# A change to a kernel

A Trainium2 kernel in raw Bass. Each change is traced through the code before it is run; then its result is given, and at the end why.

## The inputs

The reference program's inputs, by name, type and shape:

~~~text
x: float32 [4096, 128]
adj: float32 [4096, 4096]
L0_gnn_h0: float32 [4096, 128]
L0_gnn_a: float32 [256, 1]
L0_gnn_temp: float32 [5]
L0_ffn_W_in: float32 [128, 644]
L0_ffn_conv_w: float32 [384, 4]
L0_ffn_conv_b: float32 [384]
L0_ffn_dt_bias: float32 [4]
L0_ffn_A_log: float32 [4]
L0_ffn_D: float32 [4]
L0_ffn_norm_w: float32 [256]
L0_ffn_W_out: float32 [256, 128]
L0_ffn_W_lin: float32 [128, 128]
L0_ffn_b_lin: float32 [128]
~~~

## The kernel

This version passes the check below. Parts that the changes do not touch are left out, as marked.

~~~python
from contextlib import ExitStack
import numpy as np
import concourse.bass as bass
from concourse import mybir
F32 = mybir.dt.float32
F32R = mybir.dt.float32r
BF16 = mybir.dt.bfloat16
I8 = mybir.dt.int8
ALU = mybir.AluOpType
ACT = mybir.ActivationFunctionType
AX_X = mybir.AxisListType.X
P = 128
# ... lines 13 to 19 left out
def gnn_ffn_kernel(nc, x, adj, h0, a, temp, W_in, conv_w, conv_b, dt_bias, A_log, D, norm_w, W_out, W_lin, b_lin, out):
    N, F = x.shape
    NT = N // P
    IT = 4
    NG = NT // IT
    JB = 8
    NB = NT // JB
    BLOCKS = IT * NB
    JH = NT // BLOCKS
# ... lines 29 to 32 left out
    assert F == P and NG % 2 == 0
# ... lines 34 to 37 left out
    adj_v = adj.rearrange("(g i p) j -> g p i j", i=IT, p=P)
    f1_dram = nc.dram_tensor("f1_tiles", (NT, P), F32, kind="Internal").ap()
    code_dram = nc.dram_tensor("edge_codes", (NT, P, NT * P), I8, kind="Internal").ap()
    with ExitStack() as ctx:
# ... lines 42 to 51 left out
        adj_in, Y2_0 = shared("adj_in", [P, 4, IT, JH * P], F32, [("Y2_0", [P, JB, 2, 2, F], F32R)])
        edges, Y2_2a = shared("edges", [P, EDGE_SLOTS, IT, P], BF16, [("Y2_2a", [P, JB, 2, F], F32R)])
        code0 = sb("code0", [P, IT, NT * P], I8)
        code1, Y2_3 = shared("code1", [P, IT, NT * P], I8, [("Y2_3", [P, JB, 2, 2, F], F32R)])
        code = [code0, code1]
# ... lines 57 to 125 left out
        NH = dt_bias.shape[0]
        HD = DI // NH
# ... lines 128 to 163 left out
        after = edge_space.take(P)
# ... lines 165 to 176 left out
        junk = y_space.take(DI)
        sum2 = y_space.take(2 * F)
        tiny = rows_space.take(16, 8)
        horner = rows_space.take(3, NH, 6)
        ps = [psum(f"ps{i}", [P, 512]) for i in range(4)]
        accA = [psum(f"accA{i}", [P, 512]) for i in range(2)]
        accC = [psum(f"accC{i}", [P, 512]) for i in range(2)]
        names = """x_in0 x_in1 x_in2 x_in3 small_in temp_in const_ready stats_done rstd_done norm_done norm_late dots_done xT_done xT_copied
            f1col_done sums_done negf_ready fmax_done spread_done shift_done bias_ready ycol_hi ycol_done yA_prod yA_hi yA_done yC_prod yC_hi yC_done roww_done featsum_done colw_done f1_done f1_copied f1_out f1_laid ysum_done colmean_done coef_done
            a1_ready adj_in0 adj_in1 adj_in2 adj_in3 signed tr_done coded maskA_ready maskC_ready mm_done acc_read summed
            spilled scaled_done feat_done pch vch codes_in0 codes_in1 codes_in2 codes_in3 y2_prod y2_prod_pool y2_hi y2_done
            rowx_in0 rowx_in1 base_done x1_done x1b_done stored0 stored1 w_in w_ready w_turned w_copied w_mult w_done
            ln_done rstd2 xn2_ready p_xT p_in p_cum p_g p_s p_y p_yT p_o xT_ready xl_ready in_read
            zt_ready nv_ready ew_ready dt_ready dam_ready conv_pre ctan_ready conv_ready halo_done gate_done
            mix_ready xdt_ready  ps_ready y_read yg_ready st_done skip_ready yT_ready ssq_ready rs_ready
            exp_done out_done zcopy cT_ready bl_ready last_feat w_joined""".split()
        S = {n: sem(n) for n in names}
        block = ctx.enter_context(nc.Block())
        R1 = NG * BLOCKS
        LEAD = 2
        SLOTS = 4
        STAGES = 5
        def wait(eng, name, value):
            if not isinstance(value, int) or value > 0:
                eng.wait_ge(S[name], value)
        def code_count(n, k, b):
            return (n - b - k * NB) + 16 if not isinstance(n, int) else (n - b - k * NB) // NB // SLOTS * 16 + 16
        def schedule(eng, slot):
            def fixed(s_):
                slot(s_, s_ % SLOTS, s_ < NT, s_ + 1 < NT, [0 <= s_ - d < NT for d in range(1, STAGES + 1)])
            for s_ in range(2 * SLOTS):
                fixed(s_)
            with eng.Fori(0, NT // SLOTS - 3) as u:
                for k in range(SLOTS):
                    slot(u * SLOTS + (k + 2 * SLOTS), k, True, True, [True] * STAGES)
            for s_ in range(NT - SLOTS, NT):
                fixed(s_)
        LAST = NT - 1
        spare = code0[:, 0:3].rearrange("p i j -> p (i j)").bitcast(F32)
        zdt_last, ztan_last = spare[:, 0:DI + NH], spare[:, DI + NH:2 * DI + NH]
        conv_last, gate_t_last = (spare[:, 1024 + i * CB * P:1024 + (i + 1) * CB * P].rearrange("p (c w) -> p c w", c=CB) for i in range(2))
        wmix_last = spare[:, 2048:2048 + NH * P].rearrange("p (h w) -> p h w", h=NH)
        def in_banks(c):
            return (accA[0], accC[0]) if isinstance(c, int) and c >= NT - 2 else (ps[2], ps[3])
        def in_buffers(c):
            if isinstance(c, int) and c == LAST:
                return zdt_last, ztan_last, conv_last, gate_t_last
            return zdt, ztan, conv, gate_t
        def mix_of(c):
            return wmix_last if isinstance(c, int) and c == LAST else wmix
        def x_turned(c):
            return accC[1][:, 3 * P:4 * P] if isinstance(c, int) and c == LAST else ps[0][:, 0:P]
        def y_turned(c):
            if isinstance(c, int) and c >= NT - 4:
                return (ps[1] if c == LAST else accC[1])[:, 0:DI]
            return ps[3][:, 0:DI]
        def g_place(c):
            return accA[1][:, 0:P] if isinstance(c, int) and c >= NT - 3 else ps[1][:, 0:P]
        def out_place(c):
            if isinstance(c, int) and c >= NT - 4:
                return (ps[1] if c == LAST else accC[1])[:, DI:DI + F]
            return ps[1][:, P:P + F]
        XCH = 4
        TPC = NT // XCH
        def series(z):
            root = np.sqrt(z)
            return np.where(z > 1e-8, 2 * np.arctanh(root) / np.maximum(root, 1e-9), 2 + 2 * z / 3)
        top = 1.0 / 9.0
        points = top / 2 * (1 - np.cos(np.pi * (np.arange(64) + 0.5) / 64))
# ... lines 246 to 252 stand in the diff
        @block.sync
        def _(sp):
            def load_x(k):
                sp.dma_start(xn[:, k * TPC:(k + 1) * TPC, :], x_v[:, k * TPC:(k + 1) * TPC, :]).then_inc(S[f"x_in{k}"], 16)
            load_x(0)
            load_x(1)
            sp.dma_start(a2_row, a[F:2 * F].rearrange("f o -> o f").broadcast_to([P, F])).then_inc(S["small_in"], 16)
            sp.dma_start(a_col[:], a[0:F]).then_inc(S["small_in"], 16)
            load_x(2)
            load_x(3)
            def load_adj(G, h, wait=True):
                row = sp.snap(G) if not isinstance(G, int) else G
                if wait:
# ... lines 266 to 275 stand in the diff
            for h in range(4, BLOCKS):
                if h == F1_AT:
                    sp.wait_ge(S["f1_copied"], 8)
                    sp.dma_start(f1_dram.rearrange("(o t) i -> o (t i)", o=1), f1_rows[0:1, :]).then_inc(S["f1_out"], 16)
                if h == F1_AT + 1:
                    sp.wait_ge(S["f1_out"], 16)
                    sp.dma_start(f1_tiles, f1_dram).then_inc(S["f1_laid"], 16)
# ... lines 283 to 296 stand in the diff
                    taken = sp.snap((T - SLOTS + 1) * NB + R1) if not isinstance(T, int) else (T - SLOTS + 1) * NB + R1 + (2 if T == SLOTS else 0)
# ... lines 298 to 310 stand in the diff
            sp.dma_start(w_zdt[:, DI:DI + NH], W_in[:, zw:zw + NH]).then_inc(S["w_in"], 16)
            sp.dma_start(w_xbc, W_in[:, DI:zw]).then_inc(S["w_in"], 16)
            sp.dma_start(w_out, W_out.rearrange("(k p) n -> p k n", p=P)).then_inc(S["w_in"], 16)
            sp.dma_start(w_lin, W_lin).then_inc(S["w_in"], 16)
            sp.dma_start(conv_wt, conv_w.rearrange("(k p) n -> p k n", p=P)).then_inc(S["w_in"], 16)
            sp.dma_start(conv_bt, conv_b.rearrange("(k p) -> p k", p=P), allow_slow_non_contiguous=True).then_inc(S["w_in"], 16)
            sp.dma_start(normw, norm_w.rearrange("(k p) -> p k", p=P), allow_slow_non_contiguous=True).then_inc(S["w_in"], 16)
            for dst, src, n in ((b_row, b_lin, P), (dt_b, dt_bias, NH), (a_row, A_log, NH)):
                sp.dma_start(dst, src.rearrange("(o c) -> o c", o=1).broadcast_to([P, n])).then_inc(S["w_in"], 16)
            heads_of = D.rearrange("(k h) -> h k", h=P // HD)
            for h in range(P // HD):
                sp.dma_start(d_col[h * HD:(h + 1) * HD], heads_of[h:h + 1].broadcast_to([HD, KB]),
                             allow_slow_non_contiguous=True).then_inc(S["w_in"], 16)
            def load_rows(T, k):
                row = sp.snap(T) if not isinstance(T, int) else T
                wait(sp, "base_done", T - 1)
                sp.dma_start(x_in[:, k], xt_v[bass.ds(row, 1)].rearrange("i p j -> (i p) j")).then_inc(S[f"rowx_in{k}"], 16)
                sp.dma_start(h0_in[:, k], h0_v[bass.ds(row, 1)].rearrange("i p j -> (i p) j")).then_inc(S[f"rowx_in{k}"], 16)
            def store(T, k):
# ... lines 330 to 336 stand in the diff
                if not isinstance(s_, int) or s_ + SLOTS - 1 < NT:
                    load_codes(s_ + (SLOTS - 1), (k + SLOTS - 1) % SLOTS)
                if then:
                    load_rows(s_ + 1, (k + 1) % 2)
                if ok[4]:
                    store(s_ - 5, (k - 1) % 2)
            schedule(nc.sync, slot)
            for c in range(NT - 5, NT):
                store(c, c % 2)
            sp.wait_ge(S["stored0"], 8 * NT)
            sp.wait_ge(S["stored1"], 8 * NT)
        @block.gpsimd
        def _(pool):
            g = nc.gpsimd
            chain = [0]
            def link(ins):
                chain[0] += 1
                ins.then_inc(S["pch"], 1)
                pool.wait_ge(S["pch"], chain[0])
            def step_to(ins):
                chain[0] += 1
                ins.then_inc(S["pch"], 1)
            def end_chain():
                g.sem_clear(S["pch"])
                chain[0] = 0
            g.memset(consts[:, 0], -0.5)
            g.memset(consts[:, 1], -1.0)
            g.memset(consts[:, 2], EPS)
            g.memset(consts[:, 3], EPS * DI)
            g.memset(ones[:], 1.0)
            g.memset(acc_s[:, :, :, F + 1:XC], 0.0)
            g.memset(ident2[:], 0.0)
            link(g.memset(ident[:], 0.0))
            g.affine_select(out=ident2[:], in_=ident2[:], compare_op=ALU.not_equal, fill=1.0, base=0,
                            pattern=[[-1, P]], channel_multiplier=1)
            g.affine_select(out=ident[:], in_=ident[:], compare_op=ALU.not_equal, fill=1.0, base=0,
                            pattern=[[-1, P]], channel_multiplier=1).then_inc(S["const_ready"], 1)
            for k in range(XCH):
                mine = slice(k * TPC, (k + 1) * TPC)
                pool.wait_ge(S["stats_done"], k + 1)
                link(g.tensor_scalar(rstd[:, mine], mv[:, mine, 1], EPS, None, ALU.add))
                if k < XCH - 1:
                    g.tensor_scalar(shift_mean[:, mine], mv[:, mine, 0], -1.0, None, ALU.mult)
                    link(g.tensor_tensor(rstd[:, mine], rstd[:, mine], consts[:, 0, mine], ALU.pow))
                    g.tensor_tensor(shift_mean[:, mine], shift_mean[:, mine], rstd[:, mine], ALU.mult).then_inc(S["rstd_done"], 1)
                else:
                    g.tensor_tensor(rstd[:, mine], rstd[:, mine], consts[:, 0, mine], ALU.pow).then_inc(S["rstd_done"], 1)
            end_chain()
            def y_product(q, side, prod):
                if q == 1 or q == 2:
                    pool.wait_ge(S["f1_done"], q * 4)
                if q == 3:
                    pool.wait_ge(S["yA_done" if side == 0 else "yC_done"], 1)
                g.tensor_tensor(y_first(q, side), xn[:, q * JB:(q + 1) * JB, :],
                                colw[:, side, q * JB:(q + 1) * JB, 0:1].broadcast_to([P, JB, F]), ALU.mult).then_inc(S[prod], 1)
            def y_low_c(q):
                pool.wait_ge(S["yC_hi"], q + 1)
                g.tensor_tensor(Y[:, q * JB:(q + 1) * JB, 1, 1, 0:F], y_first(q, 1),
                                Y[:, q * JB:(q + 1) * JB, 1, 0, 0:F].bitcast(F32), ALU.subtract).then_inc(S["yC_done"], 1)
            pool.wait_ge(S["colw_done"], 1)
            for q in range(NB):
                y_product(q, 0, "yA_prod")
                y_product(q, 1, "yC_prod")
                if q >= 1:
                    y_low_c(q - 1)
            y_low_c(NB - 1)
            pool.wait_ge(S["coef_done"], 1)
            link(g.tensor_scalar(coef[:, 0:5], grow[:, 0:5], 1.0, None, ALU.add))
            link(g.tensor_tensor(coef[:, 0:5], coef[:, 0:5], consts[:, 1, 0:5], ALU.pow))
# ... lines 406 to 412 left out
            def features(T, k):
                row = g.snap(T) if not isinstance(T, int) else T
# ... lines 415 to 417 left out
                link(g.tensor_copy(small[:, 0:2], roww[:, bass.ds(row, 1), :].rearrange("p a b -> p (a b)")))
# ... lines 419 to 433 left out
                link(g.tensor_copy(row_out[:, bass.ds(row, 1), :].rearrange("p a b -> p (a b)"), small[:, 2:6]))
                end_chain()
                g.sem_inc(S["scaled_done"], 1)
            def feature_sum(T):
                row = g.snap(T) if not isinstance(T, int) else T
                link(g.tensor_tensor(featsum[:], featsum[:], xn[:, bass.ds(row, 2), :], ALU.add))
# ... lines 440 to 470 left out
            def base_of(s_, k):
                row = g.snap(s_) if not isinstance(s_, int) else s_
                kap, wz = (row_out[:, bass.ds(row, 1), i:i + 1].rearrange("p a b -> p (a b)") for i in (3, 1))
                wait(pool, f"rowx_in{k % 2}", (s_ - k % 2) * 16 + 32)
                step_to(g.tensor_tensor(featw[:, 0], xn[:, bass.ds(row, 1), :].rearrange("p a b -> p (a b)"), kap.broadcast_to([P, F]), ALU.mult))
# ... lines 476 to 553 left out
        def _(dve):
            v = nc.vector
            def statistics(k):
# ... lines 557 to 559 left out
                for t in range(k * TPC, (k + 1) * TPC):
                    dve.wait_ge(S["vch"], t + 1)
                    last = v.bn_aggr(mv[:, t, :], stats[:, t, :])
                last.then_inc(S["stats_done"], 1)
# ... lines 564 to 582 left out
                dots(k)
            dve.wait_ge(S["dots_done"], NT)
            v.tensor_reduce(grow[:, 5:6], f2col[:], AX_X, ALU.max).then_inc(S["fmax_done"], 1)
            v.tensor_scalar(neg_f2[:], f2col[:], -1.0, None, ALU.mult).then_inc(S["negf_ready"], 1)
            dve.wait_ge(S["negf_ready"], 1)
            def biases():
                dve.wait_ge(S["spread_done"], 1)
                v.tensor_reduce(grow[:, 6:7], ps[3][:, 0:P], AX_X, ALU.max).then_inc(S["shift_done"], 1)
                dve.wait_ge(S["shift_done"], 1)
                dve.wait_ge(S["fmax_done"], 1)
                v.tensor_scalar(grow[:, 7:8], grow[:, 6:7], -1.0, SHIFT, ALU.mult, ALU.add)
                v.tensor_scalar(grow[:, 8:9], grow[:, 6:7], SLOPE - 1.0, None, ALU.mult)
                v.tensor_scalar(grow[:, 9:10], grow[:, 6:7], 1.0 - SLOPE, None, ALU.mult)
                v.tensor_scalar(grow[:, 5:6], grow[:, 6:7], -SLOPE, None, ALU.mult).then_inc(S["bias_ready"], 1)
            def y_low_a(q):
                dve.wait_ge(S["yA_hi"], q + 1)
                v.tensor_tensor(Y[:, q * JB:(q + 1) * JB, 0, 1, 0:F], y_first(q, 0),
                                Y[:, q * JB:(q + 1) * JB, 0, 0, 0:F].bitcast(F32), ALU.subtract).then_inc(S["yA_done"], 1)
            def y2_low(t):
                for side in range(2):
                    dve.wait_ge(S["y2_hi"], 2 * t + side + 1)
                    y = y2_of(t, side)
                    v.scalar_tensor_tensor(out=y[:, 1], in0=xn[:, t, :], scalar=colw[:, side, t, 0:1], in1=y[:, 0].bitcast(F32),
                                           op0=ALU.mult, op1=ALU.subtract).then_inc(S["y2_done"], 1)
            def turned(jt):
                words = ps[jt // JH % TRB][:, :].bitcast(I8)
                return words.rearrange("p (i r y) -> p i r y", i=IT, y=4)[:, :, :, 2 + jt % JH]
            def codes(G, par, jt):
                n = G * NT + jt
                dve.wait_ge(S["tr_done"], n + 1)
                rows = bass.ds(v.snap(G * 512) if not isinstance(G, int) else G * 512, 512)
                v.scalar_tensor_tensor(
                    out=code[par][:, :, jt * P:(jt + 1) * P], in0=f1_rows[:, rows].rearrange("p (i r) -> p i r", i=IT),
                    scalar=neg_f2[:, jt:jt + 1], in1=turned(jt),
                    op0=ALU.is_le, op1=ALU.subtract).then_inc(S["coded"], 1)
            def mask_c(n, src, b):
                wait(dve, "mm_done", n - (MASKS - 1))
                v.tensor_scalar(maskC[:, b % MASKS], src, 1.0 - LINK, None, ALU.is_equal).then_inc(S["maskC_ready"], 1)
            def mask1(G, par, b):
                if b >= BLOCKS:
                    G, par, b = G + 1, 1 - par, b - BLOCKS
                it, ch = b // NB, b % NB
                dve.wait_ge(S["coded"], G * NT + (NT if it else (ch + 1) * JB))
                mask_c(G * BLOCKS + b, code[par][:, it, ch * JB * P:(ch + 1) * JB * P], b)
            def sum1(T, k):
                row = v.snap(T) if not isinstance(T, int) else T
                w = roww[:, bass.ds(row, 1), 1:2].rearrange("p a b -> p (a b)")
                dve.wait_ge(S["acc_read"], T + 1)
                wait(dve, "scaled_done", T - 1)
                both = accC[k][:, 0:2 * XC].rearrange("p (a b) -> p a b", a=2)
                v.scalar_tensor_tensor(out=ps_sum[:, k], in0=both, scalar=w, in1=acc_s[:, k], op0=ALU.mult, op1=ALU.add).then_inc(S["summed"], 1)
            def feat1(T, k):
                row = v.snap(T) if not isinstance(T, int) else T
                mine = xn[:, bass.ds(row, 1), :].rearrange("p a b -> p (a b)")
                wait(dve, "feat_done", T)
                dve.wait_ge(S["scaled_done"], T + 1)
                inside = chain[0] > 0
                link(v.scalar_tensor_tensor(out=fwork[:, 0], in0=mine, scalar=k_one[:, k], in1=scaled[:, k], op0=ALU.mult, op1=ALU.add))
                link(v.tensor_scalar(fwork[:, 1], fwork[:, 0], -THRESH, THRESH, ALU.max, ALU.min))
                v.tensor_tensor(mine, fwork[:, 0], fwork[:, 1], ALU.subtract).then_inc(S["feat_done"], 1)
                if inside:
                    dve.wait_ge(S["feat_done"], T + 1)
                else:
                    end_chain()
            def supertile(G, par, first=False, last=False):
                for b in range(BLOCKS):
                    it, ch = b // NB, b % NB
                    if not (last and b + LEAD >= BLOCKS):
                        mask1(G, par, b + LEAD)
# ... lines 652 to 658 stand in the diff
                            dve.wait_ge(S["yA_done"], NB)
                        for j in range(JH):
                            codes(G + 1, 1 - par, b * JH + j)
                    if ch == 2 and not (first and it < 1):
                        sum1(G * IT + (it - 1), (it - 1) % 2)
                    if ch == 2 and not (first and it < 2):
                        feat1(G * IT + (it - 2), it % 2)
            chain = [0]
            def step(ins):
                chain[0] += 1
                ins.then_inc(S["vch"], 1)
                return chain[0]
            def link(ins):
                dve.wait_ge(S["vch"], step(ins))
            def end_chain():
                if chain[0]:
                    dve.wait_ge(S["vch"], chain[0])
                    v.sem_clear(S["vch"])
                chain[0] = 0
            chain[0] = NT
            end_chain()
            cols_hi = Y[:, :, :, 0, F:XC].bitcast(F32)
            cols_lo = Y[:, :, :, 1, F:XC]
            cols_w = colw[:].rearrange("p s t c -> p t s c")
            for jt in range(NT):
                if jt == 0:
                    dve.wait_ge(S["f1_copied"], 1)
                codes(0, 0, jt)
                if jt == 1:
                    biases()
                if jt == 3:
                    dve.wait_ge(S["colw_done"], 1)
                    v.tensor_tensor(colw[:, :, :, 1], colw[:, :, :, 0], colw[:, :, :, 0], ALU.mult).then_inc(S["colw_done"], 1)
                if jt == 5:
                    dve.wait_ge(S["ycol_hi"], 1)
                    v.tensor_tensor(cols_lo, cols_w, cols_hi, ALU.subtract).then_inc(S["ycol_done"], 1)
                if jt % JB == JB - 1:
                    y_low_a(jt // JB)
                    if jt // JB < LEAD:
                        mask1(0, 0, jt // JB)
            dve.wait_ge(S["sums_done"], 1)
            v.tensor_scalar(col_mean[:], accC[1][:, 0:F], 1.0 / N, None, ALU.mult).then_inc(S["colmean_done"], 1)
            supertile(0, 0, first=True)
            with v.Fori(0, NG // 2 - 1) as u:
                supertile(u * 2 + 1, 1)
                supertile(u * 2 + 2, 0)
            def mask2(n, k, j):
                b = j % NB
                if isinstance(n, int) and n < 2 * NB:
                    T, ch = FIRST[n]
                    dve.wait_ge(S[f"codes_in{T}"], 16)
                    mask_c(n + R1, code0[:, T, ch * JB * P:(ch + 1) * JB * P], b)
                    return
                dve.wait_ge(S[f"codes_in{k}"], code_count(n, k, b))
                mask_c(n + R1, code0[:, k, b * JB * P:(b + 1) * JB * P], b)
            G = NG - 1
            for b in range(BLOCKS):
                it, ch = b // NB, b % NB
                if b + LEAD < BLOCKS:
                    mask1(G, 1, b + LEAD)
                else:
                    mask2(b + LEAD - BLOCKS, 0, b + LEAD - BLOCKS)
                if ch == (1 if it == IT - 1 else 2):
                    sum1(G * IT + (it - 1), (it - 1) % 2)
                if ch == 2 and it < IT - 1:
                    feat1(G * IT + (it - 2), it % 2)
                for t in Y2_AT[b]:
                    y2_low(t)
            mask2(2, 0, 2)
            for t in Y2_AT[BLOCKS]:
# ... lines 729 to 788 left out
            def sum_parts(c, kc):
                row = v.snap(c) if not isinstance(c, int) else c
                dve.wait_ge(S["acc_read"], c + (NT + 1))
                dve.wait_ge(S["base_done"], c + 1)
                return step(v.scalar_tensor_tensor(
                    out=part, in0=accC[kc][:, 0:2 * F].rearrange("p (a b) -> p a b", a=2),
                    scalar=roww[:, bass.ds(row, 1), 1:2].rearrange("p a b -> p (a b)"), in1=acc_s[:, kc, :, 0:F], op0=ALU.mult, op1=ALU.add))
# ... lines 796 to 804 left out
            def update_x1(c, kc, joined):
                row = v.snap(c) if not isinstance(c, int) else c
                dve.wait_ge(S["vch"], joined)
                wait(dve, "x1b_done", c - 1)
                v.scalar_tensor_tensor(out=x1[:, kc], in0=part[:, 0], scalar=row_out[:, bass.ds(row, 1), 0:1].rearrange("p a b -> p (a b)"), in1=base[:, kc],
# ... lines 810 to 839 left out
            def convolve(c, kc, between, y_of=None):
# ... lines 841 to 866 left out
                last = step(v.tensor_scalar(two, e, 2.0, None, ALU.add))
                conv_step(4)
                dve.wait_ge(S["vch"], last)
                last = step(v.reciprocal(two, two))
                conv_step(5)
                dve.wait_ge(S["vch"], last)
                last = step(v.tensor_tensor(si, e, two, ALU.mult))
                conv_step(6)
                dve.wait_ge(S["vch"], last)
                last = step(v.tensor_tensor(horner[:, 0, :, 1:6], si.unsqueeze(2).broadcast_to([P, NH, 5]),
                                            si.unsqueeze(2).broadcast_to([P, NH, 5]), ALU.mult))
                conv_step(7)
                dve.wait_ge(S["vch"], last)
                last = step(v.tensor_tensor_scan(horner[:, 2].rearrange("p h c -> p (h c)"), horner[:, 0].rearrange("p h c -> p (h c)"),
                                                 horner[:, 1].rearrange("p h c -> p (h c)"), 0.0, ALU.mult, ALU.add))
                conv_step(8)
                dve.wait_ge(S["vch"], last)
                last = step(v.tensor_tensor(p, horner[:, 2, :, 5], si, ALU.mult))
# ... lines 885 to 887 left out
                dve.wait_ge(S["vch"], last)
                last = step(v.scalar_tensor_tensor(out=tiny[:, 2 + kc, 0:NH], in0=tiny[:, 8, 0:NH], scalar=0.0, in1=p, op0=ALU.max, op1=ALU.add))
                if off is not None:
                    y_within(off)
                dve.wait_ge(S["vch"], last)
# ... lines 893 to 904 left out
            def slot(s_, k, now, then, ok):
                def mask(j):
                    if isinstance(s_, int) and (s_ == 0 and j + LEAD < NB or s_ == 1 and j < LEAD):
                        return
                    if (now if j + LEAD < NB else then):
                        mask2(s_ * NB + (j + LEAD), (k + (j + LEAD) // NB) % SLOTS, j + LEAD)
# ... lines 911 to 969 left out
                mix(LAST - 2, masked)
                make_gate(LAST - 1, (LAST - 1) % 2)
                make_xbc(LAST - 1, (LAST - 1) % 2)
                convolve(LAST, LAST % 2, nothing, (LAST - 2, (LAST - 2) % 2))
                y_gated(LAST - 2, (LAST - 2) % 2)
                output(LAST - 3, (LAST - 3) % 2, (LAST - 3) % SLOTS)
                make_gate(LAST, LAST % 2)
                make_xbc(LAST, LAST % 2)
                mix(LAST - 1, masked_g(LAST - 1))
                output(LAST - 2, (LAST - 2) % 2, (LAST - 2) % SLOTS)
                mix(LAST, masked_g(LAST))
                y_of(LAST - 1)
                y_of(LAST)
                output(LAST - 1, (LAST - 1) % 2, (LAST - 1) % SLOTS)
                output(LAST, LAST % 2, LAST % SLOTS)
                end_chain()
            schedule(v, slot)
            drain()
        @block.scalar
        def _(act):
            s = nc.scalar
            s.preload_act_table_set("exp_and_others")
            def sign(G, h, first=False):
                n = G * BLOCKS + h
                act.wait_ge(S[f"adj_in{h % 4}"], (G * 4 + (h // 4 + 1)) * 16)
                if not first:
                    wait(act, "tr_done", (n - EDGE_SLOTS + 1) * JH)
                pair = edges[:, h % EDGE_SLOTS].bitcast(I8).rearrange("p i (w e) -> p i e w", e=JH)
                s.activation(pair, adj_in[:, h % 4].rearrange("p i (e w) -> p i e w", e=JH), ACT.Relu, bias=FREE, scale=HUGE).then_inc(S["signed"], 1)
            def f1_copy(c):
                act.wait_ge(S["f1_done"], c + 1)
                s.copy(f1_rows[:, c * 512:(c + 1) * 512], f1_bank(c)[:, :]).then_inc(S["f1_copied"], 1)
            def normalise(k):
                act.wait_ge(S["rstd_done"], k + 1)
                for t in range(k * TPC, (k + 1) * TPC):
                    s.activation(xn[:, t, :], xn[:, t, :], ACT.Identity, bias=shift_mean[:, t:t + 1], scale=rstd[:, t:t + 1]).then_inc(S["norm_done"], 1)
            def turned_copy(q):
                act.wait_ge(S["xT_done"], q + 1)
                s.copy(xnT[:, q * 512:(q + 1) * 512], accA[q % 2][:, :]).then_inc(S["xT_copied"], 1)
            normalise(0)
            turned_copy(0)
            normalise(1)
            turned_copy(1)
            normalise(2)
            f1_copy(0)
            sign(0, 0, first=True)
            sign(0, 1, first=True)
            for q in range(2, 5):
                turned_copy(q)
            sign(0, 2, first=True)
            turned_copy(5)
            turned_copy(6)
            sign(0, 3, first=True)
            act.wait_ge(S["bias_ready"], 1)
            s.activation(colw[:, 0, :, 0], f2col[:], ACT.Exp, bias=grow[:, 7:8])
            s.activation(colw[:, 1, :, 0], f2col[:], ACT.Exp, bias=grow[:, 5:6], scale=SLOPE).then_inc(S["colw_done"], 1)
            turned_copy(7)
            sign(0, 4)
            act.wait_ge(S["colw_done"], 2)
            s.copy(Y[:, :, :, 0, F:XC], colw[:].rearrange("p s t c -> p t s c")).then_inc(S["ycol_hi"], 1)
            def y_high_one(q, side):
                act.wait_ge(S["yC_prod" if side else "yA_prod"], q + 1)
                s.copy(Y[:, q * JB:(q + 1) * JB, side, 0, 0:F], y_first(q, side)).then_inc(S["yC_hi" if side else "yA_hi"], 1)
            def y2_high(t):
                act.wait_ge(S["feat_done" if t < NT - 2 else "last_feat"], t + 1 if t < NT - 2 else 1)
                if t == 0:
                    act.wait_ge(S["signed"], NG * BLOCKS)
                if t == JB:
                    act.wait_ge(S["coded"], NG * NT)
# ... lines 1039 to 1045 stand in the diff
                    act.wait_ge(S["maskC_ready"], used)
                for side in range(2):
                    s.activation(y2_of(t, side)[:, 0], xn[:, t, :], ACT.Copy, scale=colw[:, side, t, 0:1]).then_inc(S["y2_hi"], 1)
            def mask_a(n, src, b):
                wait(act, "mm_done", n - (MASKS - 1))
                s.activation(maskA[:, b % MASKS], src, ACT.Relu, bias=1.0 - LINK, scale=-1.0).then_inc(S["maskA_ready"], 1)
            def mask1(G, par, b):
                if b >= BLOCKS:
                    G, par, b = G + 1, 1 - par, b - BLOCKS
                it, ch = b // NB, b % NB
                act.wait_ge(S["coded"], G * NT + (NT if it else (ch + 1) * JB))
                mask_a(G * BLOCKS + b, code[par][:, it, ch * JB * P:(ch + 1) * JB * P], b)
            def read_acc(T, k, cols, round_two=0):
                row = s.snap(T) if not isinstance(T, int) else T
                early = 2 if round_two and isinstance(T, int) and T == 0 else 0
                act.wait_ge(S["mm_done"], T * NB + (NB + early + round_two * R1))
                if round_two:
                    wait(act, "x1_done", T - 1)
                else:
                    wait(act, "scaled_done", T - 1)
                w = roww[:, bass.ds(row, 1), 0:1].rearrange("p a b -> p (a b)")
                src = accA[k][:, 0:2 * cols].rearrange("p (a b) -> p a b", a=2)
                if round_two:
                    s.mul(acc_s[:, k, :, 0:cols], src, w).then_inc(S["acc_read"], 1)
# ... lines 1070 to 1075 stand in the diff
                    if not last:
# ... lines 1077 to 1082 stand in the diff
            f1_copy(2)
            y_high_one(0, 0)
            sign(0, 5)
            f1_copy(3)
            y_high_one(0, 1)
            f1_copy(4)
            sign(0, 6)
            f1_copy(5)
            f1_copy(6)
            sign(0, 7)
            f1_copy(7)
            y_high_one(1, 0)
            sign(0, 8)
            y_high_one(1, 1)
            mask1(0, 0, 0)
            sign(0, 9)
            act.wait_ge(S["temp_in"], 16)
            s.activation(grow[:, 0:5], grow[:, 0:5], ACT.Exp, scale=-1.0).then_inc(S["coef_done"], 1)
            sign(0, 10)
            sign(0, 11)
            y_high_one(2, 0)
            sign(0, 12)
            y_high_one(2, 1)
            mask1(0, 0, 1)
            sign(0, 13)
            sign(0, 14)
            y_high_one(3, 0)
            sign(0, 15)
            act.wait_ge(S["f1col_done"], 1)
            s.activation(hcol[:, 0], accA[1][:, 0:NT], ACT.Relu, bias=grow[:, 8:9], scale=SLOPE - 1.0)
            s.activation(hcol[:, 1], accA[1][:, 0:NT], ACT.Relu, bias=grow[:, 9:10], scale=1.0 - SLOPE).then_inc(S["roww_done"], 1)
            y_high_one(3, 1)
            act.wait_ge(S["roww_done"], 1)
            s.activation(roww[:, :, 0], hcol[:, 0], ACT.Exp, bias=-SHIFT, scale=-1.0)
            s.activation(roww[:, :, 1], hcol[:, 1], ACT.Exp, scale=-1.0).then_inc(S["roww_done"], 1)
            supertile(0, 0, first=True)
            with s.Fori(0, NG // 2 - 1) as u:
                supertile(u * 2 + 1, 1)
                supertile(u * 2 + 2, 0)
            def mask2(n, k, j):
                b = j % NB
                if isinstance(n, int) and n < 2 * NB:
                    T, ch = FIRST[n]
                    act.wait_ge(S[f"codes_in{T}"], 16)
                    mask_a(n + R1, code0[:, T, ch * JB * P:(ch + 1) * JB * P], b)
                    return
                act.wait_ge(S[f"codes_in{k}"], code_count(n, k, b))
                mask_a(n + R1, code0[:, k, b * JB * P:(b + 1) * JB * P], b)
            G = NG - 1
            for b in range(BLOCKS):
                it, ch = b // NB, b % NB
                if b + LEAD < BLOCKS:
                    mask1(G, 1, b + LEAD)
                else:
# ... lines 1137 to 1142 stand in the diff
            for t in Y2_AT[BLOCKS][:-2]:
                y2_high(t)
            read_acc(NT - 1, 1, XC)
            for t in Y2_AT[BLOCKS][-2:]:
                y2_high(t)
            mask2(3, 0, 3)
            for t in range(NT - 4, NT):
                y2_high(t)
            def turn_c(c, kc):
                act.wait_ge(S["conv_ready"], c + 1)
                wait(act, "p_y", c - 1)
                s.copy(cT[0:DS, kc], xbc[DS:P, kc, CB - 1]).then_inc(S["cT_ready"], 1)
            def copy_xT(c):
                act.wait_ge(S["p_xT"], c + 1)
                wait(act, "p_in", c)
                s.copy(xn2T, x_turned(c)).then_inc(S["xT_ready"], 1)
            def read_inputs(c, kc):
                zdt, _, conv, _ = in_buffers(c)
                first, second = in_banks(c)
                own = isinstance(c, int) and c == LAST
                act.wait_ge(S["p_in"], c + 1)
                if not own:
                    wait(act, "dt_ready", c)
                    wait(act, "gate_done", c)
                s.copy(zdt, first[:, 0:DI + NH]).then_inc(S["zcopy"], 1)
                wait(act, "conv_pre", c - 1)
                s.copy(hist[:, kc, :, TAPS - 1:], second[:, 0:CB * P].rearrange("p (c w) -> p c w", c=CB))
                if not own:
                    wait(act, "conv_ready", c)
                for cb in range(CB):
                    m = s.activation(conv[:, cb], second[:, cb * P:(cb + 1) * P], ACT.Identity, bias=conv_bt[:, cb:cb + 1],
                                     scale=conv_wt[:, cb, TAPS - 1:TAPS])
                m.then_inc(S["in_read"], 1)
                if not own:
                    act.wait_ge(S["in_read"], c + 1)
                    wait(act, "conv_pre", c)
                    s.copy(hist[:, 1 - kc, :, 0:TAPS - 1], hist[:, kc, :, P:P + TAPS - 1]).then_inc(S["halo_done"], 1)
            def exp_logit(c):
                act.wait_ge(S["nv_ready"], c + 1)
                wait(act, "dt_ready", c)
                s.activation(tiny[:, 10, 0:NH], tiny[:, 9, 0:NH], ACT.Exp).then_inc(S["ew_ready"], 1)
            def tanh_z(c):
                zdt, ztan, _, _ = in_buffers(c)
                act.wait_ge(S["zcopy"], c + 1)
                s.activation(ztan, zdt[:, 0:DI], ACT.Tanh).then_inc(S["zt_ready"], 1)
            def second_norm(c, kc):
                act.wait_ge(S["rstd2"], c + 1)
                wait(act, "p_xT", c - 1)
                s.activation(xn2[:, kc], x1[:, kc], ACT.Identity, bias=tiny[:, 1, 2:3], scale=tiny[:, 1, 1:2]).then_inc(S["xn2_ready"], 1)
            def tanh_conv(c):
                _, _, conv, gate_t = in_buffers(c)
                act.wait_ge(S["conv_pre"], c + 1)
                if not (isinstance(c, int) and c == LAST):
                    wait(act, "conv_ready", c)
                s.activation(gate_t, conv, ACT.Tanh).then_inc(S["ctan_ready"], 1)
            def decays(c, kc):
                act.wait_ge(S["p_cum"], c + 1)
                wait(act, "p_s", c)
                wait(act, "y_read", c - 1)
                wait(act, "ps_ready", c - 1)
                s.activation(tiny[:, 4 + kc, :], ps[2][:, 0:2 * NH], ACT.Exp)
                wait(act, "mix_ready", c)
                s.activation(expD, ps[3][:, 0:NH * P].rearrange("p (h w) -> p h w", h=NH), ACT.Exp).then_inc(S["exp_done"], 1)
                for h in range(NH):
                    m = s.activation(xdt[:, h * HD:(h + 1) * HD], ps[2][:, P + h * HD:P + (h + 1) * HD], ACT.Copy,
                                     scale=tiny[:, 2 + kc, h:h + 1])
                    m.then_inc(S["xl_ready"], 1)
            def decayed_x(c):
                s.copy(bl, ps[2][:, P + DI:P + DI + P]).then_inc(S["bl_ready"], 1)
                act.wait_ge(S["exp_done"], c + 1)
                act.wait_ge(S["xl_ready"], (c + 1) * NH)
                for h in range(NH):
                    last = s.activation(xdtd[:, h * HD:(h + 1) * HD], xdt[:, h * HD:(h + 1) * HD], ACT.Copy, scale=expD[:, h, P - 1:P])
                last.then_inc(S["xdt_ready"], 1)
# ... lines 1217 to 1225 left out
            def slot(s_, k, now, then, ok):
                def mask(j):
                    if isinstance(s_, int) and (s_ == 0 and j + LEAD < NB or s_ == 1 and j < LEAD):
                        return
                    if (now if j + LEAD < NB else then):
                        mask2(s_ * NB + (j + LEAD), (k + (j + LEAD) // NB) % SLOTS, j + LEAD)
# ... lines 1232 to 1294 left out
        def _(pe):
            t_ = nc.tensor
            def turn(G, b, first=False):
                pe.wait_ge(S["signed"], G * BLOCKS + b + 1)
                if not (first and b < TRB):
                    pe.wait_ge(S["coded"], G * NT + (b - TRB + 1) * JH)
                for it in range(IT):
                    m = t_.matmul(ps[b % TRB][:, it * P:(it + 1) * P], edges[:, b % EDGE_SLOTS, it], ident2[:], start=True, stop=True)
# ... lines 1303 to 1367 left out
            def supertile(G, par, first=False, last=False):
                for b in range(BLOCKS):
                    it, ch = b // NB, b % NB
                    if first and b < LEAD:
# ... lines 1372 to 1376 left out
                    if ch == 0 and not (first and it < 2):
                        free_acc(G * IT + (it - 2))
                    products(G * BLOCKS + b, it % 2, b, ch, XC, 1 if first and it == 0 else None)
                    if not last:
# ... lines 1381 to 1403 left out
            with t_.Fori(0, NG // 2 - 1) as u:
                supertile(u * 2 + 1, 1)
                supertile(u * 2 + 2, 0)
            supertile(NG - 1, 1, last=True)
# ... lines 1408 to 1598 left out
~~~

## The check

Each version is built for the chip and then run in the instruction-level simulator with its race detector on. The run must end, and the outputs must be finite and agree with the reference within bounds. A version can fail by a data race, a semaphore race, a deadlock, NaN or inf, wrong values, a read of memory that it has not written, or a refusal by the build. The simulator fills memory that was never written with NaN and refuses most reads of bytes that still belong to an earlier tile. The race detector takes semaphore waits and drains, with what follows from them, as order. Queue order serves between TensorE's matmuls and transposes, except in the row-tile case below; on another engine it does not order a compute instruction's write after an earlier compute instruction's read, whatever the distance. It also counts as data races, when nothing orders them, two engines on one PSUM bank and 32-partition quadrant, reads included; two matmuls from different row tiles of one tiling mode into one bank and quadrant; and two Pool instructions in which different Q7 cores both read or both write the same 16 partitions, the cores being counted from each operand's start partition. A wait on an engine's compute instruction covers its earlier compute instructions. Most reads of SBUF or PSUM bytes last written under another tensor's name are refused, padding included.

## Change 1, to the kernel above

~~~diff
--- before.py
+++ after.py
@@ -246,7 +246,7 @@
         log_c = [float(c) for c in np.polynomial.Polynomial.fit(points, series(points), 5, domain=[0, top]).convert().coef]
         def f1_bank(c):
             return accC[0] if c % 2 else accC[1]
-        SPILL_AT = (5, 8, 11, 14)
+        SPILL_AT = 2
         F1_AT = 13
         FIRST = [(0, 0), (0, 1), (0, 2), (1, 0), (1, 1), (0, 3), (1, 2), (1, 3)]
         Y2_AT = [[0, 1], [2, 3], [], [4, 5], [6, 7], [8, 9], [], [10, 11], [12, 13], [14, 15], [], [16, 17], [18, 19], [20, 21], [22], [23], [24, 25, 26, 27]]
@@ -266,10 +266,6 @@
                     sp.wait_ge(S["signed"], G * BLOCKS + (h - 3))
                 src = adj_v[bass.ds(row, 1), :, :, h * JH * P:(h + 1) * JH * P].rearrange("g p i j -> (g p) i j")
                 sp.dma_start(adj_in[:, h % 4], src).then_inc(S[f"adj_in{h % 4}"], 16)
-            def spill(G, par, it):
-                row = sp.snap(G * IT + it) if not isinstance(G, int) else G * IT + it
-                sp.wait_ge(S["coded"], (G + 1) * NT)
-                sp.dma_start(code_dram[bass.ds(row, 1)].rearrange("i p j -> (i p) j"), code[par][:, it]).then_inc(S["spilled"], 16)
             for h in range(4):
                 load_adj(0, h, wait=False)
             sp.dma_start(grow[:, 0:5], temp.rearrange("(o c) -> o c", o=1).broadcast_to([P, 5])).then_inc(S["temp_in"], 16)
@@ -283,14 +279,10 @@
                 load_adj(0, h)
             for h in range(BLOCKS):
                 load_adj(1, h)
-                if h in SPILL_AT:
-                    spill(0, 0, SPILL_AT.index(h))
             with nc.sync.Fori(1, NG // 2) as u:
                 for par in range(2):
                     for h in range(BLOCKS):
                         load_adj(u * 2 + par, h)
-                        if h in SPILL_AT:
-                            spill(u * 2 + (par - 1), 1 - par, SPILL_AT.index(h))
             def load_codes(T, k):
                 row = sp.snap(T) if not isinstance(T, int) else T
                 if not isinstance(T, int) or T >= SLOTS:
@@ -298,13 +290,11 @@
                     sp.wait_ge(S["maskA_ready"], taken)
                     sp.wait_ge(S["maskC_ready"], taken)
                 sp.dma_start(code0[:, k, :], code_dram[bass.ds(row, 1)].rearrange("i p j -> (i p) j")).then_inc(S[f"codes_in{k}"], 16)
-            sp.wait_ge(S["spilled"], 16 * IT * (NG - 1))
+            sp.wait_ge(S["spilled"], 16 * (NG - 1))
             sp.wait_ge(S["maskA_ready"], R1 - BLOCKS)
             sp.wait_ge(S["maskC_ready"], R1 - BLOCKS)
             for T in range(SLOTS - 1):
                 load_codes(T, T)
-            for it in range(IT):
-                spill(NG - 1, 1, it)
             sp.wait_ge(S["mm_done"], R1 - NB + 1)
             zw = DI + CB * P
             sp.dma_start(w_zdt[:, 0:DI], W_in[:, 0:DI]).then_inc(S["w_in"], 16)
@@ -330,7 +320,7 @@
                 row = sp.snap(T) if not isinstance(T, int) else T
                 sp.wait_ge(S["out_done"], T + 1)
                 sp.dma_start(out_v[bass.ds(row, 1)].rearrange("i p j -> (i p) j"), outb[:, k]).then_inc(S[f"stored{k}"], 16)
-            sp.wait_ge(S["spilled"], 16 * IT * NG)
+            sp.wait_ge(S["spilled"], 16 * NG)
             sp.wait_ge(S["mm_done"], R1)
             load_rows(0, 0)
             def slot(s_, k, now, then, ok):
@@ -652,7 +642,7 @@
                     if not last:
                         if b == 0:
                             wait(dve, "maskA_ready", G * BLOCKS)
-                            wait(dve, "spilled", G * IT * 16)
+                            wait(dve, "spilled", G * 16)
                         if first and b == 0:
                             dve.wait_ge(S["f1_copied"], 8)
                             dve.wait_ge(S["yC_done"], NB)
@@ -1039,7 +1029,7 @@
                 if t == 2 * JB:
                     act.wait_ge(S["tr_done"], NG * NT)
                 if t == 3 * JB:
-                    act.wait_ge(S["spilled"], NG * IT * 16)
+                    act.wait_ge(S["spilled"], NG * 16)
                 if t >= 3 * JB:
                     used = R1 - BLOCKS + ((t - 3 * JB) // 2 + 1) * NB
                     act.wait_ge(S["maskA_ready"], used)
@@ -1070,6 +1060,10 @@
                 else:
                     s.mul(acc_q[:, k], src[:, :, F + 1], w)
                     s.mul(acc_s[:, k, :, 0:F + 1], src[:, :, 0:F + 1], w).then_inc(S["acc_read"], 1)
+            def spill(G, par, last):
+                row = s.snap(G * IT) if not isinstance(G, int) else G * IT
+                act.wait_ge(S["coded"], (G + 1) * NT + (0 if last else 1))
+                s.dma_start(code_dram[bass.ds(row, IT)].rearrange("i p j -> p i j"), code[par][:]).then_inc(S["spilled"], 16)
             def supertile(G, par, first=False, last=False):
                 for b in range(BLOCKS):
                     it, ch = b // NB, b % NB
@@ -1077,6 +1071,8 @@
                         sign(G + 1, b)
                     if not (last and b + LEAD >= BLOCKS):
                         mask1(G, par, b + LEAD)
+                    if b == SPILL_AT:
+                        spill(G, par, last)
                     if ch == 1 and not (first and it == 0):
                         read_acc(G * IT + (it - 1), (it - 1) % 2, XC)
             f1_copy(1)
@@ -1137,6 +1133,8 @@
                     mask2(b + LEAD - BLOCKS, 0, b + LEAD - BLOCKS)
                 if ch == (0 if it == IT - 1 else 1):
                     read_acc(G * IT + (it - 1), (it - 1) % 2, XC)
+                if b == SPILL_AT:
+                    spill(G, 1, True)
                 for t in Y2_AT[b]:
                     y2_high(t)
             mask2(2, 0, 2)
~~~

### Trace

1. The diff, hunk by hunk.
- `SPILL_AT` goes from four block indices to the single 2.
- SP loses `spill(G, par, it)`, which waited `coded` >= (G+1)*NT and moved one `code[par][:, it]` per DMA with 16 on `spilled`.
- The SP prologue and SP loop lose their spill calls.
- SP's wait before the first code loads becomes `spilled` >= 16*(NG-1), and the `spill(NG - 1, 1, it)` calls after those loads go.
- SP's later wait becomes 16*NG.
- The DVE wait at b == 0 becomes G*16.
- ACT's wait in `y2_high` at t == 3*JB becomes NG*16.
- ACT gains `spill(G, par, last)`: one DMA of all of `code[par]` into IT rows of `code_dram`, 16 on `spilled`. It is called at b == 2 in `supertile` and in the unrolled last group.

2. Sizes. `Y2_AT` reaches t = 27 and `range(NT - 4, NT)` supplies the rest, so NT = 32. IT = 4 then gives NG = 8, NB = 4, BLOCKS = 16, JH = 2 and R1 = 128. There are eight spills, G = 0..7. Totals: 16*(NG-1) = 112 and 16*NG = 128. The old totals were four times these with four DMAs per group, so the counts agree.

3. Is the new DMA legal? The source is `code[par][:]`, [128, 4, 4096] int8, with partitions in dim 0. The destination `code_dram[bass.ds(row, IT)]` rearranged to `p i j` is [128, 4, 4096]. The last dim is a contiguous 4096 bytes on both sides, there is no cast, and the outer dim is 128. A DMA issued from ACT is HWDGE. Rows: G = 7 gives 28..31, inside 32. The descriptor count is far below 65,535. Nothing is wrong here.

4. Does ACT block forever at b == 2? For G = 0 the wait is `coded` >= 33. DVE issues `codes(1, 1, 0)` at b == 0 of its supertile 0. That needs `maskA_ready` >= 0, `spilled` >= 0, `f1_copied` 8, `yC_done` and `yA_done`; ACT supplies the copies and high parts before its supertile. It also needs `tr_done` 33, which needs `signed` 17, from `sign(1, 0)` at ACT's b = 0. A middle trip, G = 3: `coded` >= 129 needs DVE past `spilled` >= 48, which spills 0..2 give, and `maskA_ready` >= 48, all earlier ACT work. PE's exact turn order is partly left out, but the printed lines show no cycle. In the last group the wait is `coded` >= 256, which is reached in DVE's supertile 6.

5. Reuse of `code[par]` inside the loop. Group G+2's codes go into `code[par]` during DVE supertile G+1, whose b == 0 waits `spilled` >= (G+1)*16. With G = 1, codes of group 3 wait for 32, the total of spills 0 and 1. Can spill 2 contribute to that 32? It is issued only after `coded` >= 3*32+1 = 97, and the 97th code is issued by DVE behind that same wait for 32. The `+ 1` therefore orders each new spill after the DVE wait for its predecessor. That closes for G = 1..6.

6. The last spill uses `(0 if last else 1)`. Is spill 7 ordered after spill 6? Spill 6 is issued at ACT's b = 2 of supertile 6, after `coded` >= 225. Spill 7 is issued at ACT's b = 2 of the last group, after `coded` >= 256. Codes 225..256 are all issued by DVE in supertile 6, behind only `spilled` >= 96. So `coded` = 256 says nothing of spill 6's completion.

7. Could another ACT wait between the two supply the order? ACT passes the remaining `sign`, `mask1` and `read_acc` calls, waiting on `adj_in*`, `tr_done`, `coded`, `mm_done` and `scaled_done`. None follows a wait on `spilled` >= 112. DVE's unrolled last group has no `spilled` wait at all, its highest being 96 at supertile 6. The SP wait for 112 comes after the SP loop, hence after every `load_adj`. What SP issues behind it are code loads, first used by `mask2` at b = 14 of the last group, well after b == 2. No printed line lets spill 7 depend on that wait.

8. What the SP wait then means. `sp.wait_ge(S["spilled"], 16 * (NG - 1))` asks for 112 while spills 6 and 7 may both be in flight. The Trainium skill's DMA page says completion is not FIFO per issuing engine, and that two in-flight DMAs sharing a semaphore can fill a count with each other's partial increments. From 96, some units can be spill 6's and the others spill 7's. The old code issued spill 7 on SP after this wait, so only spills of groups up to 6 could meet the count. That ordering was removed with the SP block.

9. The consequence in memory. After 112, SP runs `load_codes(0, 0)` to `load_codes(2, 2)`, writing `code0[:, 0..2]`. Spill 6 has par 0 and reads all of `code0`. If spill 7's increments helped reach 112, the loads overwrite bytes still being read. The waits on `maskA_ready` and `maskC_ready` >= 112 cover mask reads only. The root is the ambiguous count on `spilled`.

10. Remaining places. SP's 128 and ACT's 128 at t = 24 are the complete total, so no other increment can meet them. Rows 28..31 are loaded only after SP's 128. Y2_3 over `code1` is written after ACT's 128. These hold.

11. Weighing. Shapes, space and progress look sound, and steady-state spills are guarded. The fault is the increment of the last spill, unordered with SP's wait for 112 on every schedule. A simulated run may well reach 112 from spill 6 alone with good values, so the order check should speak first, as a semaphore race; the related `code0` data race is the second candidate. The forecast is a failure by semaphore race.

Verdict before the run: it fails with a semaphore race (chance of passing: 14 in 100).

### Result

The version failed with a semaphore race.

~~~text
SemaphoreRace: Activation (I-5540) increments semaphore 152:spilled from 112 to 128 and is not ordered after SP (I-392)'s wait for it >= 112, which can be met by Activation (I-5316) (incremented it to 112) and also by this update: on hardware the wait may pass after either.
~~~

## Trying a fix

Steps 6 to 8 found this: Activation I-5540 is spill 7 (112 to 128), I-5316 is spill 6 (to 112), and SP I-392 is the wait for 112. Spill 7 must follow spill 6's completion; a wait on ACT supplies that without moving the DMA.

~~~diff
--- before.py
+++ after.py
@@ -1064,4 +1064,6 @@
                 row = s.snap(G * IT) if not isinstance(G, int) else G * IT
                 act.wait_ge(S["coded"], (G + 1) * NT + (0 if last else 1))
+                if last:
+                    act.wait_ge(S["spilled"], G * 16)
                 s.dma_start(code_dram[bass.ds(row, IT)].rearrange("i p j -> p i j"), code[par][:]).then_inc(S["spilled"], 16)
             def supertile(G, par, first=False, last=False):
~~~

The last call has G = 7, so ACT waits for 112, which only spills 0 to 6 can supply. Spill 7 then follows every increment that SP counted, and the loads into `code0` follow spill 6's reads. Spill 6 is already issued and needs nothing later from ACT, so no cycle arises. Earlier spills keep their `+ 1` guard. The remaining risk is a second fault in left-out lines that the first one hid. Chance of passing: 88 in 100.

The patched version passed the check.

The run confirms that ACT's wait for 112 orders the last spill. It was not run on a chip. The patch cures the fault and keeps the single DMA per group on ACT. It gives up any overlap of spills 6 and 7, and ACT may stand at `b == SPILL_AT` until spill 6 has landed. A semaphore of its own for the last spill, with SP's and ACT's waits for 128 changed to wait on both semaphores, should be another cure, not run.

## Why change 1 failed

An increment that a wait for at least a count did not count, and that could stand in for one that it did count, must be ordered after that wait, or after the increments which it did count. Before the change SP issued `spill(NG - 1, 1, it)` itself, behind its own wait, and that order protected these lines. A chip could be harmed in the way steps 8 and 9 give: SP could load into `code0` while spill 6 still reads it (not run).

The trace in hindsight. The forecast was right, and by the reported cause. Steps 6 and 7 decided it, and they hold in what they conclude. The recount agrees: 7*16 = 112, 8*16 = 128, (6+1)*32+1 = 225, 8*32 = 256. Step 7's list of what ACT passes between spills 6 and 7 is incomplete: the last group's `y2_high` calls at b = 0 and 1 also wait on `feat_done` and `signed`. Neither follows SP's wait for 112, so the step's conclusion stands. The second fault named, the `code0` overwrite in step 9, is absent from the patched version, since only spills 0 to 6 can then meet 112. Step 4's progress rested partly on PE lines left out, and step 10's placing of `Y2_3` on the unprinted `y2_of`.

To carry over. When a DMA moves to another engine's queue, check for each partial-count wait on its semaphore that every increment which the wait does not count is still ordered after that wait, or after the increments that the wait counts; program order on the old queue may have been the only thing that ensured it.
